# A change to a kernel

A Trainium2 kernel in raw Bass. Each change is traced through the code before it is run; then its result is given, and at the end why.

## The inputs

From the reference program:

~~~python
kernel_name = 'mk_gnn_resnorm_d2_gnn_r8_0cd9f9'
~~~

The reference program's inputs, by name, type and shape:

~~~text
x: float32 [12500, 128]
src: int32 [400000]
dst: int32 [400000]
edge_attr_64: float32 [400000, 64]
edge_weight: float32 [400000]
node_vec: float32 [12500]
L0_gnn_time_w: float32 [32]
L0_gnn_time_b: float32 [32]
L0_gnn_Wq: float32 [128, 128]
L0_gnn_bq: float32 [128]
L0_gnn_Wk: float32 [128, 128]
L0_gnn_bk: float32 [128]
L0_gnn_Wv: float32 [128, 128]
L0_gnn_bv: float32 [128]
L0_gnn_We: float32 [96, 128]
L0_gnn_Wskip: float32 [128, 128]
L0_gnn_bskip: float32 [128]
L1_gnn_W: float32 [128, 128]
L1_gnn_b: float32 [128]
~~~

## The kernel

This version passes the check below. Parts that the changes do not touch are left out, as marked.

~~~python
from contextlib import ExitStack
import numpy as np
import concourse.bass as bass
from concourse import mybir
F32 = mybir.dt.float32
I32 = mybir.dt.int32
BF16 = mybir.dt.bfloat16
ALU = mybir.AluOpType
ACT = mybir.ActivationFunctionType
AX = mybir.AxisListType
P = 128
G = 4
UNROLL0, UNROLL1 = 16, 8
ROUND = 8
BATCH = 2
# ... lines 16 to 31 left out
def build(nc, x, src, dst, attr, weight, node_vec, time_w, time_b, Wq, bq, Wk, bk, Wv, bv, We, Wskip, bskip, W1, b1, out):
    N, C = x.shape
    E, MSG = attr.shape
    TD = time_w.shape[0]
    HEADS, CH = 2, C // 2
    KV = 2 * C + 1
# ... lines 38 to 42 left out
    STEPS = -(-(ST + NB - 1) // UNROLL0) * UNROLL0
# ... lines 44 to 53 left out
    CHUNK = G * UNROLL1
# ... lines 55 to 64 left out
    assert UNROLL0 == 2 * ROUND and ROUND % BATCH == 0 and TILES == (ST - 1) * G + 1
    ctx = ExitStack()
    with ctx:
# ... lines 68 to 90 left out
        We1 = sb("We1", [TD + MSG, C])
        wrow = sb("wrow", [P, TD])
        brow = sb("brow", [P, TD])
# ... lines 94 to 104 left out
        VS = 2 * ROUND
# ... lines 106 to 113 left out
        vR = room(VS * G * HEADS * HB).rearrange("p (s g h c) -> p s g h c", s=VS, g=G, h=HEADS)
        base_of = room(STEPS)
        node_of = room(STEPS)
        turns = room(BATCH * G * TD).rearrange("p (b t) -> p b t", t=TD)
        wv = room(2 * G * HEADS * HB).rearrange("p (s g h c) -> p s g h c", s=2, g=G, h=HEADS)
        qb = room(QS * C).rearrange("p (s c) -> p s c", s=QS)
        took = room(VS * G * 4).rearrange("p (s g a) -> p s g a", s=VS, g=G)
# ... lines 121 to 126 left out
        before = sb("before", [P, 1])
# ... lines 128 to 131 left out
        KS = 8
        kv = sb("kv", [P, KS, G, KV])
        kv_flat = kv[:, :, :, :].rearrange("p s g c -> p (s g c)")
        idx = sb("idx", [P, KS, G], I32)
        feat = sb("feat", [P, KS, G, TD + MSG])
        feat_flat = feat[:, :, :, :].rearrange("p s g c -> p (s g c)")
# ... lines 138 to 144 left out
        featT = featT_all[0:TD + MSG, :, :]
        rel = sb("rel", [P, 2, BATCH * G])
        kve_all = sb("kve", [P, KS * G * C + 4])
# ... lines 148 to 172 left out
        RING_T = 8 * CHUNK
        ring_t = part(RING_T * 4).rearrange("p (t a) -> p t a", a=4)
        taken = part(KS * G * 4).rearrange("p (s g a) -> p s g a", s=KS, g=G)
        in_blk = part(G * P).bitcast(BF16).rearrange("p (k e) -> p k e", k=2)
        rel1 = part(KS * G // 2).bitcast(BF16).rearrange("p (s g) -> p s g", g=G)
        off1 = part(KS * G).rearrange("p (s g) -> p s g", g=G)
        seg_rel = part(2 * SEGMENT * 2).rearrange("p (h b a) -> p h b a", h=2, a=2)
        pick1 = part(2 * G).rearrange("p (s g) -> p s g", g=G)
        assert rest1[0] <= KS * G * KV
# ... lines 182 to 187 left out
        assert MT * 2 * (C + 1) <= KS * G * C + 4 and PER * (ENDS - BEGIN) <= KS * G * C + 4 and PER % MT == 0 and PER % RING1 == 0
        seg_oh = oh_all[:, RING1 * G * P:RING1 * G * P + SEG_OH * SEGMENT * 2 * P].rearrange("p (h b a n) -> p h b a n", h=SEG_OH, b=SEGMENT, a=2)
        assert MT == 4 * SEGMENT and UNROLL1 % (MT // SEGMENT) == 0
        blk_row = feat_flat[:, RING1 * 2 * P:RING1 * 2 * P + KS * G * P // 2].bitcast(BF16).rearrange("p (k e) -> p k e", k=KS)
# ... lines 192 to 246 left out
        featT_ps = banks[1][0:TD + MSG, :]
# ... lines 248 to 260 left out
        s_tdump, s_ndump, s_took, s_gather = sem("s_tdump"), sem("s_ndump"), sems("s_took", ROUND), sems("s_gather", KS)
        s_msg, s_q, s_bc, s_drow = sems("s_msg", KS), sems("s_q", QS), sems("s_bc", QS), sem("s_drow")
        s_oh, s_oht, s_rel0, s_pen, s_gap = sem("s_oh"), sem("s_oht"), sem("s_rel0"), sem("s_pen"), sem("s_gap")
        s_rel, s_arg, s_ang, s_enc, s_feat, s_featc = sem("s_rel"), sem("s_arg"), sem("s_ang"), sem("s_enc"), sem("s_feat"), sem("s_featc")
# ... lines 265 to 297 left out
        def wait(eng, s, value):
            if not isinstance(value, int) or value > 0:
                eng.wait_ge(s, value)
        class Step:
            def __init__(self, i, k, unroll=UNROLL0):
                self.i, self.k, self.unroll = i + k // unroll, k % unroll, unroll
                self.s = unroll * self.i + self.k
            def before(self, n):
                return self.s - n + 1
            def batch(self):
                return self.unroll // BATCH * self.i + self.k // BATCH
            def round(self):
                return self.unroll // ROUND * self.i + self.k // ROUND
            def use(self, slots):
                return self.unroll // slots * self.i + self.k // slots + 1
        LOOPS, LOOPS1 = STEPS // UNROLL0, STEPS1 // UNROLL1
        def Step1(i, k):
            return Step(i, k, UNROLL1)
        def exists(st, steps):
            return not isinstance(st.s, int) or 0 <= st.s < steps
        def encodings(st):
            k = st.k % KS
            return feat[:, k:k + BATCH, :, 0:TD].rearrange("p s g c -> p (s g) c")
        def at(i, k, *stages, steps=STEPS, unroll=UNROLL0):
            for stage_of, ahead in stages:
                if exists(Step(i, k + ahead, unroll), steps):
                    stage_of(Step(i, k + ahead, unroll))
        def first_of(k, ahead, n):
            return (k + ahead) % n == 0
# ... lines 327 to 332 stand in the diff
                body(i)
            body(LOOPS - 2)
            body(LOOPS - 1)
        def rounds(eng, body, loops=LOOPS):
            body(0)
            with near_loop(eng, 1, loops - 1) as i:
                body(i)
            body(loops - 1)
        def second(eng, body):
            body(-2, True, False)
            body(-1, True, False)
            body(0, True, False)
            with near_loop(eng, 1, BEGIN - 1) as i:
                body(i, True, False)
            body(BEGIN - 1, True, True)
            body(BEGIN, True, True)
            with near_loop(eng, BEGIN + 1, LOOPS1 - 1) as i:
                body(i, True, True)
            body(LOOPS1 - 1, True, True)
            body(LOOPS1 - 1, False, True)
            with near_loop(eng, LOOPS1, ENDS - 1) as i:
                body(i, False, True)
            body(ENDS - 1, False, True)
        def at1(i, k, *stages):
            for stage_of, ahead in stages:
                st = Step1(i, k + ahead)
                if exists(st, STEPS1):
# ... lines 360 to 393 left out
        def node_rounds(eng, body):
            body(0)
            with eng.Fori(1, FG // 2 - 1) as i:
                body(i)
            body(FG // 2 - 1)
# ... lines 399 to 418 left out
        def _(sp):
# ... lines 420 to 428 left out
            for j, (w, b) in enumerate(((Wq, bq), (Wskip, bskip), (Wk, bk), (Wv, bv))):
                sp.dma_start(W[:, j * C:(j + 1) * C], w).then_inc(s_load, 16)
                sp.dma_start(bias[:, j * C:(j + 1) * C], b.rearrange("(a c) -> a c", a=1).to_broadcast([P, C])).then_inc(s_load, 16)
            sp.dma_start(We1[:, :], We).then_inc(s_load, 16)
            for row, v in ((wrow, time_w), (brow, time_b)):
                sp.dma_start(row[:, :], v.rearrange("(a d) -> a d", a=1).to_broadcast([P, TD])).then_inc(s_load, 16)
            sp.dma_start(W1n[:, :], W1).then_inc(s_load, 16)
            sp.dma_start(b1b[:, :], b1.rearrange("(a c) -> a c", a=1).to_broadcast([P, C])).then_inc(s_load, 16)
# ... lines 437 to 489 left out
            def SpStep(i, k):
                return Step(i, k, ROUND)
            def parity(i):
                return i & 1 if isinstance(i, int) else within(sp.compute_val(i & 1), 1)
            def took_load(st, grp, half, landed=0, formed=0):
                wait(sp, s_took[st.k], landed)
                if st.k == 0:
                    wait(sp, s_rel0, formed)
                slot = half * ROUND + st.k
                if not isinstance(half, int):
                    slot = within(slot, VS - 1)
                sp.dma_start(took[:, bass.ds(slot, 1), :, :].rearrange("p s g a -> p (s g) a"),
                             tables_d[:, bass.ds(grp * G, G), :]).then_inc(s_took[st.k], 16)
            def step_load(st, half, other, landed, formed, freed, rows, walked):
                k, r, n = st.k, st.k % QS, 2 * st.k
                follows = exists(SpStep(st.i + 1, 0), STEPS)
                later, row, rest, blk = several(mybir.EngineType.SP, walk_i[0:1, k, :], E)
                later, grp = within(later, GROUPS - 1), within(blk * -1 + st.s, GROUPS - 1)
                row, rest, blk = within(row, E - P), within(rest, E - G * P), within(blk, NB - 1)
                if k == ROUND - 1 and follows:
                    sp.dma_start(walk_i[:, :, :], walk_d[bass.ds(ROUND * (st.i + 1), ROUND), :].rearrange("(o s) a -> o s a", o=1)).then_inc(s_steps, 16)
                if follows:
                    took_load(SpStep(st.i + 1, k), later, other, landed, formed)
                from_prev = nodes_d[bass.ds(grp * G * P, G * P + 1)].rearrange("(a n) -> a n", a=1).to_broadcast([2, G * P + 1])
                wait(sp, s_feat, st.before(KS))
                sp.dma_start(feat[:, k, 0, TD:TD + MSG], attr[bass.ds(row, P), :]).then_inc(s_msg[k], 16)
                sp.dma_start(feat[:, k, 1:G, TD:TD + MSG],
                             attr[P:E, :][bass.ds(rest, (G - 1) * P), :].rearrange("(g p) c -> p g c", p=P)).then_inc(s_msg[k], 16)
                wait(sp, s_oht, st.before(QS))
                sp.dma_start(node_row_of[:, r, :], nodes_d[1:1 + GROUPS * G * P][bass.ds(grp * (G * P), G * P)].rearrange("(a n) -> a n", a=1)
                             .to_broadcast([P, G * P])).then_inc(s_bc[r], 16)
                wait(sp, s_qg, st.before(QS))
                sp.dma_start(qb[:, r, :], q_d[bass.ds(blk * P, P), :]).then_inc(s_q[r], 16)
                if k == 0:
                    wait(sp, s_pen, freed)
# ... lines 525 to 531 stand in the diff
            def step_loads(i):
                half, other = parity(i), parity(i + 1)
                landed, formed, freed, rows, walked = (v if isinstance(i, int) else sp.compute_val(v) for v in (16 * (i + 1), i, i - 1, 16 * ROUND * i, 16 * (i + 2)))
                for k in range(ROUND):
                    step_load(SpStep(i, k), half, other, landed, formed, freed, rows, walked)
            for k in range(ROUND):
                blk = several(mybir.EngineType.SP, blk_i[0:1, k:k + 1], NB - 1)[0]
                took_load(SpStep(0, k), within(blk * -1 + k, GROUPS - 1), 0)
            rounds(sp, step_loads, STEPS // ROUND)
            sp.wait_ge(s_wv, STEPS)
            sp.wait_ge(s_acc, STEPS)
            def close0_load(g, k):
                sp.dma_start(as_blocks(f_in[k]), rows_of(xs_d, g)).then_inc(s_fin[k], 16)
            close0_load(0, 0)
            close0_load(1, 1)
            with sp.Fori(0, FG // 2 - 1) as i:
                for k in range(2):
                    sp.wait_ge(s_f[k], F_PARTS * i + 4)
                    close0_load(2 * i + k + 2, k)
            def chunk_load(m):
                at = (m & 7) * CHUNK
                if not isinstance(m, int):
                    at = within(sp.compute_val(at), 7 * CHUNK)
                if not isinstance(m, int) or m > 1:
                    sp.wait_ge(s_posw, UNROLL1 * (m - 1) + 1)
                sp.dma_start(ring_t[:, bass.ds(at, CHUNK), :], tables_d[:, bass.ds(m * CHUNK, CHUNK), :]).then_inc(s_chunk, 16)
            def row_load(st):
                wait(sp, s_inblk, st.before(KS))
                sp.dma_start(blk_row[0:NB, st.k, :], blk_d[bass.ds(st.s * (G * P), G * P)].rearrange("(a n) -> a n", a=1)
                             .to_broadcast([NB, G * P])).then_inc(s_msg[st.k], 16)
# ... lines 562 to 569 left out
            def loads1(i, pairs, segs):
                if segs and pairs:
                    done = 16 * G * (UNROLL1 // RING1) * (i - 1)
                    freed = Step1(i, ROWS_AHEAD).before(KS)
# ... lines 574 to 589 left out
            for n in range(KS):
# ... lines 591 to 593 left out
            for n in range(KS, ROWS_AHEAD):
# ... lines 595 to 605 left out
            for n in range(STEPS1, STEPS1 + ROWS_AHEAD - UNROLL1):
                sp.wait_ge(s_msg[n % KS], LOADED + 16 * (n // KS + 1))
            with near_loop(sp, LOOPS1, ENDS) as i:
                loads1(i, False, True)
            def close1_store(g, k):
                sp.wait_ge(s_fdone, FG + g + 1)
                sp.dma_start(rows_of(out, g), as_blocks(f_out[k])).then_inc(s_gout[k], 16)
            with sp.Fori(0, FG // 2 - 1) as i:
                for k in range(2):
                    close1_store(2 * i + k, k)
            close1_store(FG - 2, 0)
            sp.wait_ge(s_fdone, 2 * FG)
            sp.dma_start(out[full:full + (FB - 1) * P, :].rearrange("(j p) c -> p j c", p=P),
                         as_blocks(f_out[1])[:, 0:FB - 1, :]).then_inc(s_gout[1], 16)
            sp.dma_start(out[N - TAIL:N, :], as_blocks(f_out[1])[0:TAIL, FB - 1, :]).then_inc(s_gout[1], 16)
            sp.wait_ge(s_gout[0], 16 * (FG // 2))
            sp.wait_ge(s_gout[1], 16 * (FG // 2) + 16)
        @block.gpsimd
        def _(pool):
            pool.iota(icol_i[:, :], pattern=[[0, 1]], base=0, channel_multiplier=1).then_inc(s_iota, 1)
            pool.iota(istep_i[:, :], pattern=[[1, STEPS]], base=0, channel_multiplier=0).then_inc(s_iota, 1)
            for k in range(2):
                pool.wait_ge(s_nout[k], 48 * (FG // 2))
            def gather_stage(st):
                k, j = st.k % KS, st.k
                pool.wait_ge(s_took[j % ROUND], 16 * st.use(ROUND))
                wait(pool, s_kve, st.before(KS))
                pool.nop(nofuse=True)
# ... lines 634 to 658 stand in the diff
            pool.tensor_copy(ipair, ipair_i).then_inc(s_pair, 1)
            pool.wait_ge(s_pair, 2)
            pool.memset(acc1[:, :], 0.0).then_inc(s_acc1, 1)
            pool.wait_ge(s_acc1, 1)
            pool.wait_ge(s_base1, 1)
            pool.tensor_scalar(place1_i, base1[64:65, :], HEADS * HB / P, None, ALU.mult).then_inc(s_pair, 1)
            pool.wait_ge(s_pair, 3)
            pool.wait_ge(s_left, 2)
            pool.tensor_tensor(ipair[0:1, :], ipair[0:1, :], base1[0:1, :], ALU.subtract).then_inc(s_pair, 1)
            pool.wait_ge(s_pair, 4)
            pool.tensor_scalar(col1_i, ipair[0:1, :], 1.0 / P, None, ALU.mult).then_inc(s_tab1, 1)
            def scatters(i):
                for k in range(UNROLL1):
                    st = Step1(i, k)
                    pool.wait_ge(s_rows, st.s + 1)
                    pool.wait_ge(s_idx1, st.s + 1)
                    pool.nop(nofuse=True)
                    for g in range(G):
                        pool.indirect_dma_start(msg_d, bass.IndirectOffsetOnAxis(ap=idx[:, k, g:g + 1], axis=0),
                                                sum_ring[:, k % RING1, g, :], None).then_inc(s_scat[k % RING1], 16)
            rounds(pool, scatters, LOOPS1)
        @block.tensor
        def _(pe):
            pe.wait_ge(s_ident, 1)
            def table_round(j, k, n):
                pe.wait_ge(s_tc, j + 1)
                wait(pe, s_tw, j - 1)
# ... lines 686 to 692 left out
            for bank, (lo, hi) in zip(WALK_BANKS, chunks(TILES - 1)):
                pe.matmul(bank[:, 0:hi - lo], ident[:, P - 1:P].to_broadcast([P, P]), dst_t[:, lo:hi], start=True, stop=True).then_inc(s_last, 1)
# ... lines 695 to 736 left out
            def feat_stage(st):
                k = st.k % KS
                pe.wait_ge(s_msg[k], 32 * st.use(KS))
                pe.wait_ge(s_enc, st.batch() + 1)
                wait(pe, s_featc, st.s)
                for g in range(G):
                    op = pe.transpose(featT_ps[:, g * P:(g + 1) * P], feat[:, k, g, :], ident[:, :])
                op.then_inc(s_feat, 1)
# ... lines 745 to 773 left out
            def small_stage(st):
# ... lines 775 to 780 left out
                for a, terms in enumerate((((pm[:, end:end + 1], plus),), ((pen[:, 0:1], plus), (ms[:, 0:1], minus)), ((gap[:, end:end + 1], plus),),
                                           ((drow[:, st.k // ROUND, 1:2], plus),))):
                    for j, (col, by) in enumerate(terms):
                        op = pe.matmul(small_ps[:, a * ROWS:(a + 1) * ROWS], col.to_broadcast([ROWS, P]), by, start=(j == 0), stop=(j == len(terms) - 1))
# ... lines 785 to 792 left out
            def body(i):
                for k in range(UNROLL0):
                    if first_of(k, 5, ROUND):
                        at(i, k, (alphaT_stage, 5))
                    at(i, k, (feat_stage, 15), (sum_stage, 1), (q_stage, 14), (e_stage, 15))
                    if first_of(k, 5, ROUND):
                        at(i, k, (small_stage, 5))
                    if first_of(k, 4, ROUND):
                        at(i, k, (newT_stage, 4))
            pipeline(pe, body)
# ... lines 803 to 815 left out
            def row1_stage(st):
                pe.wait_ge(s_rel1, st.s + 1)
                wait(pe, s_woh, st.before(2))
                for g in range(G):
                    op = pe.matmul(banks[(1, 6)[st.k % 2]][:, g * P:(g + 1) * P], rel1[:, st.k, g:g + 1].to_broadcast([P, P]), ident_b[:, :],
# ... lines 821 to 860 left out
        def _(act):
            act.wait_ge(s_const, 2)
            def table_round(j, k, n):
# ... lines 864 to 866 left out
                act.activation(here[:, :, 0].bitcast(I32), found[:, :, 0], ACT.Copy)
                act.activation(here[:, :, 3], found[:, :, 0], ACT.Copy)
                op = act.activation(here[:, :, 1:3], found[:, :, 1:3], ACT.Copy)
                op.then_inc(s_tw, 1)
            table_rounds(act, table_round)
            act.wait_ge(s_lut, 1)
            act.activation(lu_t, banks[2][:, 0:NB], ACT.Copy).then_inc(s_luc, 1)
            act.wait_ge(s_w1t, 1)
            act.activation(W1T[:, :], banks[5][:, 0:C], ACT.Copy).then_inc(s_w1c, 1)
            def turned(i):
                for n in range(2 * FB):
                    b = 2 * FB * i + n
                    act.wait_ge(s_xt, b + 1)
                    wait(act, s_proj, b - 1)
                    act.activation(xT[:, n % 2, :], banks[n % 2][:, 0:P], ACT.Copy).then_inc(s_xtc, 1)
            node_rounds(act, turned)
            def weigh_stage(st):
                n = st.round()
                act.wait_ge(s_ex, n + 1)
                act.wait_ge(s_kve, st.s + 1)
                wait(act, s_agg, st.before(2))
                for g in range(G):
                    for h in range(HEADS):
                        op = act.activation(wv[:, st.k % 2, g, h, :], vR[:, st.k, g, h, :], ACT.Copy,
                                            scale=weights[:, st.k // ROUND, g, st.k % ROUND, h:h + 1])
                op.then_inc(s_wv, 1)
            def featc_stage(st):
                act.wait_ge(s_feat, st.s + 1)
                wait(act, s_e, st.before(2))
                act.activation(featT[:, st.k % 2, :], featT_ps, ACT.Copy).then_inc(s_featc, 1)
            def sine_stage(st):
# ... lines 898 to 903 stand in the diff
                wait(act, s_new, n)
                wait(act, s_small, n)
                act.activation(gap, drow[:, par, 1:G * P + 1], ACT.Identity, scale=-1.0, bias=drow[:, par, 0:1]).then_inc(s_gap, 1)
            def smallc_stage(st):
                n = st.round()
                act.wait_ge(s_small, n + 1)
                wait(act, s_first, n)
                act.activation(small[:, :, :].rearrange("p a r -> p (a r)"), small_ps, ACT.Copy).then_inc(s_smallc, 1)
            def exp_stage(st):
                n = st.round()
                act.wait_ge(s_shift, n + 1)
                wait(act, s_wv, ROUND * (n - 1))
                act.activation(weights[:, st.k // ROUND, :, :, :].rearrange("p g s h -> p (g s h)"), shifted[:, :], ACT.Exp, bias=zero[:, :]).then_inc(s_ex, 1)
            def dropx_stage(st):
                n = st.round()
                act.wait_ge(s_drop, n + 1)
                wait(act, s_keep, 3 * n)
# ... lines 921 to 927 stand in the diff
                    at(i, k, (featc_stage, 15), (weigh_stage, 2), *sines, *gaps, *exps, *smalls)
            act.wait_ge(s_const2, 1)
            act.wait_ge(s_load, 16 * N_LOADS)
            pipeline(act, body)
            def root0(i, k):
                act.wait_ge(s_f[k], F_PARTS * (i + 1) - 1)
                act.activation(std[:, k, :], mv[:, k, :, 1], ACT.Sqrt, bias=eps[:, :]).then_inc(s_fsq, 1)
            def close0(i):
                for k in range(2):
                    root0(i, k)
            close0(0)
            act.wait_ge(s_pblk, len(chunks(PAIRS)))
            for bank, (lo, hi) in zip(WALK_BANKS, chunks(PAIRS)):
                op = act.activation(base1[:, lo:hi], bank[:, 0:hi - lo], ACT.Copy, scale=float(P))
            op.then_inc(s_base1, 1)
            with act.Fori(1, FG // 2) as i:
                close0(i)
            act.wait_ge(s_pblk, len(chunks(PAIRS)) + len(chunks(SEGS)))
            for bank, (lo, hi) in zip(WALK_BANKS, chunks(SEGS)):
                op = act.activation(seg_base[:, lo:hi], bank[:, 0:hi - lo], ACT.Copy, scale=float(-P))
            op.then_inc(s_base1, 1)
            def posw_stage(st):
                act.wait_ge(s_rank, st.s + 1)
                if st.k == 0:
                    act.wait_ge(s_chunk, 16 * (st.i + 1))
                act.activation(ring_t[:, bass.ds(ring_of(st), G), 0], banks[(0, 7)[st.k % 2]][:, 0:G], ACT.Copy).then_inc(s_posw, 1)
            def take1(st):
                cols = values(mybir.EngineType.Activation, col1_i, st, COLS - 1)
                act.wait_ge(s_posw, st.s + 1)
                wait(act, s_idx1, st.before(KS))
                for g in range(G):
                    at = within(cols[g] & (RING_T - 1), RING_T - 1)
                    op = act.activation(taken[:, st.k, g, :], ring_t[:, bass.ds(at, 1), :].rearrange("p t a -> p (t a)"), ACT.Copy)
                op.then_inc(s_take1, 1)
            def rows_out(st):
                act.wait_ge(s_sum, st.s + 1)
                wait(act, s_scat[st.k % RING1], 16 * G * (st.use(RING1) - 1))
                for g in range(G):
                    act.activation(sum_ring[:, st.k % RING1, g, 0:C], banks[2 + st.k % 2][:, g * P:(g + 1) * P], ACT.Copy, scale=taken[:, st.k, g, 2:3])
                act.activation(sum_ring[:, st.k % RING1, :, C], taken[:, st.k, :, 3], ACT.Copy).then_inc(s_rows, 1)
            def off_stage(st):
                act.wait_ge(s_rel1, st.s + 1)
                wait(act, s_pick, st.before(KS))
# ... lines 971 to 990 left out
        def _(dve):
# ... lines 992 to 1011 left out
            dve.tensor_scalar(trash[:, :], irow[:, 0:RING1 * G], float(P), icol[:, 0:1], ALU.mult, ALU.add)
# ... lines 1013 to 1015 left out
            dve.tensor_scalar(minus_id[:, :], ident[0:ROWS, 0:ROWS], -1.0, None, ALU.mult)
# ... lines 1017 to 1025 left out
            dve.tensor_scalar(raw[:, 1, 0:NT * P], raw_i[:, 1, 0:NT * P], FAR, None, ALU.mult)
            dve.tensor_scalar(raw[0:TREST, 1, NT * P:RAW], raw_i[0:TREST, 1, NT * P:RAW], FAR, None, ALU.mult).then_inc(s_far, 1)
            whole, last = (slice(0, P), slice(0, NT * P)), (slice(0, TREST), slice(NT * P, RAW))
            for ps, es in (whole, last):
                op = dve.tensor_scalar(raw[ps, 0, es], raw_i[ps, 0, es], 1.0 / P, -(P - 1) / (2.0 * P), ALU.mult, ALU.add)
# ... lines 1031 to 1036 left out
            for ps, es in (whole, last):
                op = dve.tensor_scalar(row_blk[ps, es], raw[ps, 0, es], MAGIC, None, ALU.subtract)
            op.then_inc(s_hist, 1)
            dve.wait_ge(s_tw, NT + 1)
            dve.tensor_scalar(thr[:, :], icol[:, :], float(P), float(P), ALU.mult, ALU.add).then_inc(s_cmp, 1)
# ... lines 1042 to 1060 left out
            dve.tensor_tensor(istep[:, :], istep[:, :], base_was[:, :], ALU.subtract).then_inc(s_cmp, 1)
# ... lines 1062 to 1064 left out
            dve.tensor_scalar(walk_all[:, :, 1], istep[0:1, :], float(G * P), float(E - P), ALU.mult, ALU.min)
            dve.tensor_scalar(walk_all[:, :, 2], istep[0:1, :], float(G * P), float(E - G * P), ALU.mult, ALU.min)
            dve.tensor_scalar(base_was[:, :], base_was[:, :], float(P), None, ALU.mult).then_inc(s_tab, 1)
            dve.wait_ge(s_load, 16 * N_LOADS)
            dve.tensor_scalar(W[:, 0:C], W[:, 0:C], CH ** -0.5, None, ALU.mult)
            dve.tensor_scalar(bias[:, 0:C], bias[:, 0:C], CH ** -0.5, None, ALU.mult)
            dve.tensor_scalar(wrow[:, :], wrow[:, :], 0.5 / PI, None, ALU.mult)
            dve.tensor_scalar(brow[:, :], brow[:, :], 0.5 / PI, 0.25, ALU.mult, ALU.add).then_inc(s_const2, 1)
# ... lines 1073 to 1090 left out
            dve.tensor_scalar(at_pair[:, :], before1[:, :], icol[:, 0:1], float(P), ALU.add, ALU.mult)
            def halves(out, step, at):
                dve.wait_ge(s_hist, at)
                dve.tensor_scalar(out, out, MAGIC, None, ALU.add).then_inc(s_hist, 1)
                dve.wait_ge(s_hist, at + 1)
                dve.tensor_scalar(out, out, MAGIC, None, ALU.subtract).then_inc(s_hist, 1)
            dve.wait_ge(s_zero, 16 * (4 + -(-NT // PIECE)))
            dve.tensor_scalar(h_lo, srcf_t[:, 0:THIST], 1.0 / P, -(P - 1) / (2.0 * P), ALU.mult, ALU.add).then_inc(s_hist, 1)
            halves(h_lo, P, 4)
            dve.wait_ge(s_hist, 6)
            dve.tensor_scalar(h_hi, h_lo, 1.0 / 16, -7.5 / 16, ALU.mult, ALU.add).then_inc(s_hist, 1)
            halves(h_hi, 16, 7)
            dve.wait_ge(s_hist, 9)
            dve.scalar_tensor_tensor(out=h_lo, in0=h_hi, scalar=-16.0, in1=h_lo, op0=ALU.mult, op1=ALU.add).then_inc(s_hist, 1)
            dve.wait_ge(s_ndump, 16 * NDUMPS)
            dve.wait_ge(s_hist, 10)
            for j in range(H_CHUNKS):
                n = min(P, THIST - j * P)
                wait(dve, s_hmm, j - 1)
                dve.tensor_tensor(h_oh[j % 2][0][:, 0:n, :], h_lo[:, j * P:j * P + n].unsqueeze(2).to_broadcast([P, n, 16]),
                                  irow[:, 0:16].unsqueeze(1).to_broadcast([P, n, 16]), ALU.is_equal)
                dve.tensor_tensor(h_oh[j % 2][1][:, 0:n, :], h_hi[:, j * P:j * P + n].unsqueeze(2).to_broadcast([P, n, 7]),
                                  irow[:, 0:7].unsqueeze(1).to_broadcast([P, n, 7]), ALU.is_equal).then_inc(s_hoh, 1)
# ... lines 1114 to 1118 left out
            dve.tensor_tensor(h_diag, banks[2][:, 0:NT_R * 56].rearrange("p (r t h) -> p r t h", t=8, h=7),
                              h_t.unsqueeze(1).unsqueeze(3).to_broadcast([P, NT_R, 8, 7]), ALU.mult).then_inc(s_hist, 1)
# ... lines 1121 to 1123 left out
            dve.tensor_tensor(h_wide.rearrange("p (n l) -> p n l", l=16), h_sum.rearrange("p r h -> p (r h)").unsqueeze(2).to_broadcast([P, NT_R * 7, 16]),
                              h_l.unsqueeze(1).to_broadcast([P, NT_R * 7, 16]), ALU.mult).then_inc(s_hoh, 1)
# ... lines 1126 to 1131 left out
            own = ident[:, 0:BINS].unsqueeze(1).to_broadcast([P, NT_R, BINS])
            for r in range(NT_R):
                op = dve.tensor_tensor_scan(t_cum[:, r, :], ones[:, 0:BINS], t_cnt[:, r, :], 0.0, ALU.mult, ALU.add)
            op.then_inc(s_hist, 1)
            dve.tensor_tensor(t_mine2, t_cnt, own, ALU.mult).then_inc(s_hist, 1)
            dve.wait_ge(s_hist, 16)
            dve.tensor_tensor(t_mine, t_cum, own, ALU.mult)
            dve.tensor_reduce(h_own, t_mine2, AX.X, ALU.add).then_inc(s_hist, 1)
            dve.wait_ge(s_hist, 17)
            dve.tensor_reduce(h_col, t_mine, AX.X, ALU.add).then_inc(s_hist, 1)
            dve.wait_ge(s_hist, 18)
            dve.tensor_tensor(h_ex, h_col, h_own, ALU.subtract).then_inc(s_hist, 1)
            dve.wait_ge(s_hist, 19)
            dve.tensor_tensor(h_ex[:, 1:NT_R], h_ex[:, 1:NT_R], h_col[:, 0:NT_R - 1], ALU.subtract).then_inc(s_hist, 1)
            dve.wait_ge(s_hist, 20)
            for r, (first, _, _, _) in enumerate(TURNS):
                m = first // CHUNK
                dve.tensor_scalar(jump[:, m:m + 1], h_ex[:, r:r + 1], float(TURNS[r - 1][1] * P) if r else -1.0, None, ALU.add)
            dve.tensor_scalar(h_col, h_col, 1.0 / 256, -127.5 / 256, ALU.mult, ALU.add).then_inc(s_hist, 1)
            halves(h_col, 256, 21)
            dve.wait_ge(s_hist, 23)
            for r in range(NT_R):
                op = dve.tensor_scalar(at_seg[:, r:r + 1], h_col[:, r:r + 1], float(-(-TURNS[r][1] // 2) - 1), icol[:, 0:1], ALU.min, ALU.add)
            op.then_inc(s_hist, 1)
            dve.wait_ge(s_hist, 24)
            dve.tensor_scalar(at_seg[:, :], at_seg[:, :], float(P), None, ALU.mult)
            dve.wait_ge(s_tdump, 16)
            dve.memset(vR[:, :, :, :, CH], 1.0)
            dve.tensor_copy(base_of[:, :], base_was)
# ... lines 1161 to 1166 stand in the diff
                    done = ANG * st.batch()
                    if n:
                        dve.wait_ge(s_ang, done + n)
                    else:
                        dve.wait_ge(s_arg, st.batch() + 1)
                    if n == 0:
                        op = dve.tensor_tensor(a, a, brow[:, :].unsqueeze(1).to_broadcast([P, BATCH * G, TD]), ALU.add)
                    elif n == 1:
                        wait(dve, s_ang, done)
                        op = dve.tensor_scalar(t, a, MAGIC, None, ALU.add)
                    else:
                        op = dve.scalar_tensor_tensor(out=a, in0=t, scalar=MAGIC, in1=a, op0=ALU.subtract, op1=ALU.subtract)
                    op.then_inc(s_ang, 1)
                return stage_of
            def ve_stage(st):
                wait(dve, s_wv, st.before(VS))
                dve.wait_ge(s_e, st.s + 1)
                dve.tensor_tensor(vR[:, st.k, :, :, 0:CH], kv[:, st.k % KS, :, C:2 * C].rearrange("p g (h c) -> p g h c", h=HEADS),
                                  e_ps[st.k % 2][:, :].rearrange("p (g h c) -> p g h c", g=G, h=HEADS), ALU.add)
            def ke_stage(st):
                wait(dve, s_prod, st.before(2))
                dve.tensor_tensor(kR[:, st.k % 2, :, :], kv[:, st.k % KS, :, 0:C],
                                  e_ps[st.k % 2][:, :].rearrange("p (g c) -> p g c", g=G), ALU.add).then_inc(s_kve, 1)
            def onehotT_stage(st):
                r = st.k % QS
                dve.wait_ge(s_bc[r], 16 * st.use(QS))
                wait(dve, s_qg, st.before(QS))
                dve.tensor_scalar(ohT[:, r, :], node_row_of[:, r, :], node_of[:, bass.ds(st.s, 1)], None, ALU.is_equal).then_inc(s_oht, 1)
            def product_stage(st):
# ... lines 1196 to 1198 left out
                dve.tensor_tensor(prod[:, st.k % 2, :], kR[:, st.k % 2, :, :].rearrange("p g c -> p (g c)"), q_ps[st.k % 2][:, :], ALU.mult).then_inc(s_prod, 1)
# ... lines 1200 to 1205 left out
            def rel0_stage(st):
# ... lines 1207 to 1210 left out
                dve.tensor_tensor(rel0[:, par, :, :], took[:, st.k:st.k + ROUND, :, 1],
                                  base_of[:, bass.ds(st.s, ROUND)].unsqueeze(2).to_broadcast([P, ROUND, G]), ALU.subtract).then_inc(s_rel0, 1)
            def onehot_stage(st):
                dve.wait_ge(s_rel0, st.round() + 1)
                wait(dve, s_agg, st.before(QS))
                dve.tensor_tensor(oh[:, st.k % QS, :, :], irow[:, :].unsqueeze(1).to_broadcast([P, G, P]),
                                  rel0[:, st.k // ROUND, st.k % ROUND, :].unsqueeze(2).to_broadcast([P, G, P]), ALU.is_equal).then_inc(s_oh, 1)
            def pen_stage(st):
# ... lines 1219 to 1222 left out
                dve.tensor_tensor(pen[:, 0:G * P], drow[:, par, 0:G * P], drow[:, par, 1:G * P + 1], ALU.subtract).then_inc(s_pen, 1)
# ... lines 1224 to 1251 left out
            def first_stage(st):
# ... lines 1253 to 1255 left out
                dve.tensor_tensor(is_first[:, :].rearrange("p (s h) -> p s h", h=HEADS), of_heads(3),
                                  node_of[:, bass.ds(st.s, ROUND)].unsqueeze(2).to_broadcast([P, ROUND, HEADS]), ALU.is_equal).then_inc(s_first, 1)
            def col_stage(st):
# ... lines 1259 to 1261 left out
                dve.tensor_tensor_reduce(run_junk[:, :], before_of(st)[0:ROWS, :, :].rearrange("p s h -> p (s h)"), ident[0:ROWS, 0:ROWS], 1.0, 0.0,
                                         ALU.mult, ALU.add, run_col[:, :]).then_inc(s_col, 1)
# ... lines 1264 to 1274 left out
            def shift_stage(st):
# ... lines 1276 to 1278 left out
                dve.tensor_tensor(shifted[:, :], alpha[:, st.k // ROUND, :, :, :].rearrange("p g s h -> p (g s h)"), mT_ps, ALU.subtract).then_inc(s_shift, 1)
            def keep_part(j):
                def stage_of(st):
                    n, par = st.round(), st.k // ROUND
                    if j == 0:
                        dve.wait_ge(s_dropx, n + 1)
                        op = dve.tensor_scalar(drop[:, :], drop[:, :], 1.0, 1.0, ALU.min, ALU.subtract)
                    elif j == 1:
                        dve.wait_ge(s_keep, 3 * n + 1)
                        dve.wait_ge(s_first, n + 1)
                        op = dve.tensor_tensor(drop[:, :], drop[:, :], is_first[:, :], ALU.mult)
                    else:
                        dve.wait_ge(s_keep, 3 * n + 2)
                        wait(dve, s_acc, ROUND * (n - 1))
                        op = dve.tensor_scalar(keep[:, par, :], drop[:, :], 1.0, None, ALU.add)
                    op.then_inc(s_keep, 1)
                return stage_of
            def sum_stage(st):
                k, n = st.k, HEADS * (st.k % ROUND)
                blk = blocks[k]
                dve.wait_ge(s_agg, st.s + 1)
                dve.wait_ge(s_keep, 3 * (st.round() + 1))
                wait(dve, s_acc, st.s)
                for h in range(HEADS):
                    here = acc[:, bass.ds(blk * (HEADS * HB) + h * HB, HB)]
                    op = dve.scalar_tensor_tensor(out=here, in0=here, scalar=keep[:, k // ROUND, n + h:n + h + 1], in1=agg_ps[k % 2][:, h * HB:(h + 1) * HB],
                                                  op0=ALU.mult, op1=ALU.add)
                op.then_inc(s_acc, 1)
            blocks = {}
            def block_stage(st):
                blocks[st.k] = several(mybir.EngineType.DVE, blk_i[0:1, bass.ds(st.s, 1)], NB - 1)[0]
            def body(i):
                for k in range(UNROLL0):
# ... lines 1312 to 1317 stand in the diff
                       (sum_stage, 0), *once(8, pen_stage), *once(2, keep_part(0), keep_part(1), keep_part(2)))
            pipeline(dve, body)
            dve.wait_ge(s_acc, STEPS)
            def close0(i):
                for k in range(2):
                    dve.tensor_scalar(den[:, k, :], sums_of(2 * i + k)[:, :, CH], 1e-16, None, ALU.add).then_inc(s_f[k], 1)
                for k in range(2):
                    dve.wait_ge(s_f[k], F_PARTS * i + 1)
                    dve.reciprocal(rden[:, k, :], den[:, k, :]).then_inc(s_f[k], 1)
                for k in range(2):
                    dve.wait_ge(s_f[k], F_PARTS * i + 2)
                    dve.tensor_tensor(f_y[k].rearrange("p (j c) -> p j c", c=CH), sums_of(2 * i + k)[:, :, 0:CH],
                                      rden[:, k, :].unsqueeze(2).to_broadcast([P, FB * HEADS, CH]), ALU.mult).then_inc(s_f[k], 1)
                for k in range(2):
                    dve.wait_ge(s_f[k], F_PARTS * i + 3)
                    dve.wait_ge(s_fin[k], 16 * i + 16)
                    dve.tensor_tensor(f_y[k], f_y[k], f_in[k], ALU.add).then_inc(s_f[k], 1)
                for k in range(2):
                    dve.wait_ge(s_f[k], F_PARTS * i + 4)
                    for j in range(FB):
                        op = dve.bn_stats(stats[:, k, j, :], as_blocks(f_y[k])[:, j, :])
                    op.then_inc(s_f[k], 1)
                for k in range(2):
                    dve.wait_ge(s_f[k], F_PARTS * i + 5)
                    dve.nop(nofuse=True)
                    for j in range(FB):
                        op = dve.bn_aggr(mv[:, k, j, :], stats[:, k, j, :])
                    op.then_inc(s_f[k], 1)
# ... lines 1346 to 1348 left out
                for k in range(2):
                    dve.wait_ge(s_f[k], F_PARTS * i + 7)
                    for j in range(FB):
                        op = dve.tensor_scalar(h_of(2 * i + k)[:, j, :], as_blocks(f_y[k])[:, j, :], mv[:, k, j, 0:1], rstd[:, k, j:j + 1],
                                               ALU.subtract, ALU.mult)
# ... lines 1354 to 1364 left out
            def in_blk_stage(st):
                dve.wait_ge(s_msg[st.k], LOADED + 16 * st.use(KS))
# ... lines 1367 to 1372 left out
            def count_stage(st):
# ... lines 1374 to 1381 left out
                dve.tensor_tensor_scan(ranks[0:NB, st.k % 2, :], ones[0:NB, 0:1].to_broadcast([NB, G * P]), in_blk[0:NB, st.k % 2, :], since,
                                       ALU.mult, ALU.add).then_inc(s_carry, 1)
            def found_stage(st):
                dve.wait_ge(s_carry, st.s + st.i + 1)
                wait(dve, s_rank, st.before(4))
                dve.tensor_tensor(found1[st.k % 4][0:NB, :], ranks[0:NB, st.k % 2, :], in_blk[0:NB, st.k % 2, :], ALU.mult).then_inc(s_pos, 1)
            def rel_stage(st):
                dve.wait_ge(s_take1, st.s + 1)
                dve.tensor_tensor(rel1[:, st.k, :], taken[:, st.k, :, 1], base1[:, bass.ds(G * st.s, G)], ALU.subtract).then_inc(s_rel1, 1)
# ... lines 1391 to 1394 left out
            def pick_stage(st):
# ... lines 1396 to 1398 left out
                dve.scalar_tensor_tensor(out=pick1[:, st.k % 2, :], in0=off1[:, st.k, :], scalar=(P / 2.0) ** 2, in1=trash[:, r:r + G],
                                         op0=ALU.is_gt, op1=ALU.mult).then_inc(s_pick, 1)
# ... lines 1401 to 1408 left out
            def seg_rels(sg):
# ... lines 1410 to 1412 left out
                dve.tensor_tensor(seg_rel[:, sg.half, :, :], mt[:, b:b + SEGMENT, :, C],
                                  seg_base[:, bass.ds(sg.q, SEGMENT)].unsqueeze(2).to_broadcast([P, SEGMENT, 2]), ALU.add).then_inc(s_srel, 1)
            def seg_onehots(sg):
                dve.wait_ge(s_srel, sg.n + 1)
                wait(dve, s_sagg, sg.n - SEG_OH + 1)
                dve.tensor_tensor(seg_oh[:, sg.half, :, :, :].rearrange("p b a n -> p (b a) n"), irow[:, :].unsqueeze(1).to_broadcast([P, 2 * SEGMENT, P]),
                                  seg_rel[:, sg.half, :, :].rearrange("p b a -> p (b a)").unsqueeze(2).to_broadcast([P, 2 * SEGMENT, P]),
# ... lines 1420 to 1453 left out
            dve.tensor_scalar(seg_blk_i[0:1, 0:SEGS], seg_base[32:33, 0:SEGS], -1.0 / P, None, ALU.mult)
# ... lines 1455 to 1462 left out
            def products(g, i, k):
                yb, xin = as_blocks(f_y[k]), h_of(g)
                dve.tensor_tensor(xin, xin, b1b[:, :].unsqueeze(1).to_broadcast([P, FB, C]), ALU.add).then_inc(s_gb, 1)
# ... lines 1466 to 1479 left out
            def normalize(g, i, k):
# ... lines 1481 to 1485 left out
                for j in range(FB):
                    op = dve.tensor_scalar(as_blocks(f_out[k])[:, j, :], as_blocks(f_y[k])[:, j, :], mv[:, k, j, 0:1], rstd[:, k, j:j + 1],
                                           ALU.subtract, ALU.mult)
# ... lines 1489 to 1517 left out
~~~

## The check

Each version is built for the chip and then run in the instruction-level simulator with its race detector on. The run must end, and the outputs must be finite and agree with the reference within bounds. A version can fail by a data race, a semaphore race, a deadlock, NaN or inf, wrong values, a read of memory that it has not written, or a refusal by the build. The simulator fills memory that was never written with NaN and refuses most reads of bytes that still belong to an earlier tile.

## Change 1, to the kernel above

~~~diff
--- before.py
+++ after.py
@@ -327,6 +327,7 @@
         def near_loop(eng, lo, hi):
             return nc.Fori(lo, hi, engines=(eng.engine,), hint_back_edge=True, head_slot={eng.engine: 0})
         def pipeline(eng, body):
+            body(-2)
             body(-1)
             body(0)
             with near_loop(eng, 1, LOOPS - 2) as i:
@@ -525,7 +526,7 @@
                     wait(sp, s_gap, freed)
                     wait(sp, s_drow, rows)
                 if k % BATCH == BATCH - 1:
-                    wait(sp, s_arg, SpStep(st.i, k + 1 + ROUND).batch() - VS // BATCH + 1)
+                    wait(sp, s_rel, SpStep(st.i, k + 1 + ROUND).batch() - VS // BATCH + 1)
                 if k == ROUND - 1 and follows:
                     sp.wait_ge(s_steps, walked)
                 sp.dma_start(drow[n:n + 2, bass.ds(half, 1), :].rearrange("p k e -> p (k e)"), from_prev).then_inc(s_drow, 16)
@@ -634,25 +635,10 @@
                 for g in range(G):
                     pool.indirect_dma_start(kv[:, k, g, :], None, kv_d,
                                             bass.IndirectOffsetOnAxis(ap=took[:, j, g, 0:1].bitcast(I32), axis=0)).then_inc(s_gather[k], 16)
-            def arg_stage(st):
-                k = st.k % KS
-                for j in range(BATCH):
-                    pool.wait_ge(s_gather[k + j], 16 * G * (UNROLL0 // KS * st.i + st.k // KS + 1))
-                r = st.k // BATCH % 2
-                wait(pool, s_arg, st.batch() - 1)
-                pool.tensor_tensor(rel[:, r, :].rearrange("p (s g) -> p s g", g=G), kv[:, k:k + BATCH, :, 2 * C],
-                                   took[:, st.k:st.k + BATCH, :, 2], ALU.subtract).then_inc(s_rel, 1)
-                pool.wait_ge(s_rel, st.batch() + 1)
-                wait(pool, s_feat, st.s + BATCH - KS)
-                pool.tensor_tensor(encodings(st), rel[:, r, :].unsqueeze(2).to_broadcast([P, BATCH * G, TD]),
-                                   wrow[:, :].unsqueeze(1).to_broadcast([P, BATCH * G, TD]), ALU.mult).then_inc(s_arg, 1)
             def gathers(i):
                 for k in range(UNROLL0):
                     at(i, k, (gather_stage, 0))
-                    if k % BATCH == 0:
-                        at(i, k, (arg_stage, -BATCH))
             rounds(pool, gathers)
-            arg_stage(Step(LOOPS - 1, UNROLL0 - BATCH))
             pool.wait_ge(s_acc, STEPS)
             pool.iota(ipair_i, pattern=[[P, PAIRS]], base=0, channel_multiplier=0).then_inc(s_pair, 1)
             pool.wait_ge(s_pair, 1)
@@ -898,6 +884,14 @@
                 act.wait_ge(s_ang, ANG * (st.batch() + 1))
                 enc = encodings(st)
                 act.activation(enc, enc, ACT.Sin, bias=zero[:, :], scale=-2.0 * PI_BELOW).then_inc(s_enc, 1)
+            def arg_stage(st):
+                k = st.k % KS
+                act.wait_ge(s_rel, st.batch() + 1)
+                wait(act, s_feat, st.s + BATCH - KS)
+                for j in range(BATCH):
+                    for g in range(G):
+                        op = act.activation(feat[:, k + j, g, 0:TD], wrow[:, :], ACT.Copy, scale=rel[:, st.k // BATCH % 2, j * G + g:j * G + g + 1])
+                op.then_inc(s_arg, 1)
             def gap_stage(st):
                 n, par = st.round(), st.k // ROUND
                 act.wait_ge(s_drow, 16 * ROUND * (n + 1))
@@ -921,7 +915,7 @@
                 act.activation(drop[:, :], drop[:, :], ACT.Exp, bias=zero[:, :]).then_inc(s_dropx, 1)
             def body(i):
                 for k in range(UNROLL0):
-                    sines = [(sine_stage, 16)] if k % BATCH == 0 else []
+                    sines = [(sine_stage, 16)] if k % BATCH == 0 else [(arg_stage, 17)]
                     gaps = [(gap_stage, 7)] if first_of(k, 7, ROUND) else []
                     smalls = [(smallc_stage, 5)] if first_of(k, 5, ROUND) else []
                     exps = [(exp_stage, 3), (dropx_stage, 3)] if first_of(k, 3, ROUND) else []
@@ -1161,6 +1155,14 @@
             dve.tensor_scalar(node_of[:, :], base_was, icol[:, 0:1], FAR, ALU.add, ALU.mult).then_inc(s_tab, 1)
             dve.wait_ge(s_tab, 2)
             dve.memset(acc[:, :], 0.0)
+            def rel_stage0(st):
+                k = st.k % KS
+                for j in range(BATCH):
+                    dve.wait_ge(s_gather[k + j], 16 * G * (UNROLL0 // KS * st.i + st.k // KS + 1))
+                r = st.k // BATCH % 2
+                wait(dve, s_arg, st.batch() - 1)
+                dve.tensor_tensor(rel[:, r, :].rearrange("p (s g) -> p s g", g=G), kv[:, k:k + BATCH, :, 2 * C],
+                                  took[:, st.k:st.k + BATCH, :, 2], ALU.subtract).then_inc(s_rel, 1)
             def angle(n):
                 def stage_of(st):
                     a, t = encodings(st), turns[:, :, :]
@@ -1312,6 +1314,8 @@
                     turn = [[(angle(n), 16)] if k % BATCH == 0 else [] for n in range(ANG)]
                     def once(ahead, *stages):
                         return [(stage_of, ahead) for stage_of in stages] if first_of(k, ahead, ROUND) else []
+                    if k % BATCH == 0:
+                        at(i, k, (rel_stage0, 18))
                     at(i, k, *turn[0], (ve_stage, 14), *turn[1], (ke_stage, 14), *turn[2], (block_stage, 0), *once(5, forward_stage),
                        (onehotT_stage, 15), *once(5, backward_stage), (product_stage, 13), *once(4, run_stage, first_stage),
                        (onehot_stage, 2), *once(11, rel0_stage), *once(4, col_stage, drop_stage), (alpha_stage, 13), *once(4, new_stage), *once(3, shift_stage),
~~~

### Trace

1. The diff, in order.
   - `pipeline` gains `body(-2)` for every engine that calls it: PE, ACT and DVE in the printed lines.
   - SP's guard on `took` slots moves from `s_arg` to `s_rel`, with the same value.
   - Pool loses `arg_stage` (the subtraction into `rel`, the product into `feat`, and their waits), its calls and the trailing call.
   - ACT gains `arg_stage`: eight Copy activations from `wrow` into `feat`, scaled by `rel`, incrementing `s_arg`, at 17 ahead in odd k.
   - DVE gains `rel_stage0`: `kv` minus `took` into `rel`, incrementing `s_rel`, at 18 ahead in even k.

2. Does `body(-2)` run anything it should not? `Step(-2, k + ahead)` has s = -32 + k + ahead, and `exists` demands `0 <= st.s`. Ahead 16 with k=15 gives -1, so no old stage runs. `rel_stage0` at k=14 gives s=0, and `arg_stage` at k=15 gives s=0. Thus each new stage starts with batch 0. The printed PE, ACT and DVE bodies put all stages through `at`.

3. Is every batch covered once? In `body(-1)`, DVE k=0,2,..,14 gives s=2,4,..,16. `body(0)` continues with 18..32. A middle trip i covers 16i+18..16i+32. The last loop trip is i=LOOPS-3, whose top is 16(LOOPS-1), a real step. `body(LOOPS-2)` reaches 16·LOOPS-2 at k=12, and k=14 fails `exists`. `body(LOOPS-1)` emits neither stage. ACT with 17 and odd k covers the same steps. The symbolic step `Step(i, 32)` becomes i+2, k=0, so parity and slots stay static.

4. Is `rel` safe with two slots? DVE writes slot `st.k // BATCH % 2` after `wait(dve, s_arg, st.batch() - 1)`. Batch 2 therefore needs `s_arg` 1, so ACT has finished batch 0 on that slot. Batch 9 (s=18, k=2, slot 1) needs 8, meaning batch 7, its slot's former owner. ACT reads after `s_rel >= batch + 1`. The increment sits on the last of eight in-order activations, so it covers their reads and writes.

5. Do shapes and values match? `rel` was `(s g)`; ACT takes column `j * G + g` and writes `feat[:, k + j, g, 0:TD]`, the same order as `encodings`. Copy with a `[P,1]` fp32 scale in SBUF computes scale times input, as the Trainium skill's "ScalarE: Activation LUTs" gives. The product rel·wrow is unchanged in fp32. `wrow` is scaled by DVE before `s_const2`, and ACT waits `s_const2` and all `s_load` before its pipeline. The bytes are written before the first read.

6. Who orders `feat`? Slots k and k+1 last served steps s-8 and s-7; `wait(act, s_feat, st.s + BATCH - KS)` is s-6, which counts both transposes. For s=8 the value is 2. The attribute DMAs write the other columns. `angle(0)` waits `s_arg >= batch + 1`, and the sine on ACT waits all of `s_ang`, so no same-engine read follows without a semaphore between.

7. Who orders the reads of `kv` and `took` on DVE? For s=8 the waits are on `s_gather[0]` and `s_gather[1]` with 64·(2·0+1+1)=128, both full. Pool issued those gathers after waiting `s_took`, so the table rows have landed too. Pool's next write of the `kv` slot waits `s_kve >= s - 7`; step s-8's `ke_stage` is issued on DVE after its `rel_stage0` (14 ahead against 18). The skill calls VectorE's queue strict FIFO, and that later completion covers the earlier read. It also keeps the next gather's increments away from a wait not yet passed.

8. Is SP's changed guard enough? After SP step 15 the value is batch(24)-8+1=5. Step 16 then loads `took` for step 24, slot 8, last used by step 8 in batch 4. `s_rel >= 5` says DVE has read batch 4. Gathers for steps 8 and 9 used those indices too, and DVE waited for both. ACT never reads `took`, so `s_arg` is no longer needed. The other reader, `rel0_stage`, stays under `s_rel0`.

9. Could DVE wait for a gather that needs DVE itself? At slot t it wants gathers t+18 and t+19. The second needs `s_kve >= t + 12`; DVE slots below t have issued ke through t+13, count t+14. The first tight case, t=-10 with s=8, needs kve 2, formed at t=-14 and -13. SP must reach step t+11 to load `took` for t+19. Its preceding steps ask `s_feat` up to t+3 and `s_oht` up to t+11-QS, while DVE has issued t+15 of the latter. `s_rel0` asks rounds whose stage stood 11 ahead, and `s_pen` rounds two back. All are behind slot t.

10. Could ACT, DVE and PE close a cycle? DVE's `angle(0)` at slot t needs arg of step t+16, which ACT issues at slot t-1. Before it there stand featc(t+14) and weigh(t+1). featc needs PE's feat(t+14), at PE slot t-1, whose encoding came from ACT slot t-2 or earlier. PE slot t-2 needs printed DVE work at slots up to t-2: oneshots, products, new. weigh(t+1) needs agg(t-1), at PE slot t-2. ACT's arg wait on feat for s=t+16 is t+10, far behind PE's t+14. The chain descends each time. The wait lines of `e_stage`, `q_stage` and `sum_stage` on PE are left out, so their part rests on the visible pairings.

11. Does the removed Pool work leave a wait short? `s_rel` keeps one incrementing engine, and so does `s_arg`; final counts are STEPS/2 each. Pool's tail still begins at `s_acc >= STEPS`, and SP's `ring_t` loads over the `kv` bytes follow its `s_acc` wait. DVE's `rel_stage0` precedes all of that. The names `rel0_stage`, `rel_stage` and `rel_stage0` are distinct.

12. Are operands legal? All are SBUF fp32, with full 128 partitions from partition 0. The column stride of `kv[..., 2 * C]` was already a plain pattern, and neither engine is barred from SBUF. Register demand of the two new symbolic gather waits on DVE cannot be totalled from the printed lines.

13. Weighing: no fault was found. The riskiest access is DVE's read of `kv` and `took` 18 steps ahead, closed by the `s_gather` waits, by `s_kve` behind it in DVE order, and by SP's wait on `s_rel`. Remaining doubt lies in left-out PE waits and register use. The forecast is that the version passes.

Verdict before the run: it passes the check (chance of passing: 88 in 100).

### Result

The version passed the check. It also gave the right result on a Trainium2 chip.

## Why change 1 passed

A near version deadlocked:

~~~text
DeadlockException: Deadlock detected!
simulate(): machine quiescent with 45 timeline(s) still parked — deadlock:
  core 0 I-10067: parked on SemWait { wait: SyncWait { sync_type: semaphore, id: 169, ant_name: Some("s_ang"), wait_mode: sem_ge_imm, wait_value: Some(3), wait_reg: None }, receive_overhead_ns: 8 }
  core 0 I-15717: parked on SemWait { wait: SyncWait { sync_type: semaphore, id: 168, ant_name: Some("s_arg"), wait_mode: sem_ge_imm, wait_value: Some(1), wait_reg: None }, receive_overhead_ns: 7 }
[cut]
~~~

From that version to this one:

~~~diff
--- before.py
+++ after.py
@@ -328,4 +328,5 @@
             return nc.Fori(lo, hi, engines=(eng.engine,), hint_back_edge=True, head_slot={eng.engine: 0})
         def pipeline(eng, body):
+            body(-2)
             body(-1)
             body(0)
~~~

The easiest place to break was the pipeline fill. The rule comes from the code: a stage `ahead` of its slot runs for step 0 only if the bodies start early enough. In `body(-1)` slots begin at -16, so an ahead of 16 reaches step 0 at k=0. `rel_stage0` is 18 ahead and `arg_stage` 17, so their batch 0 belongs to slots -18 and -17. Only `body(-2)` has those, at k=14 and k=15; its other stages fail `0 <= st.s`.

Without that line, batch 0 is never formed. DVE at k=0 of `body(-1)` runs `rel_stage0` for s=2, then `angle(0)` for s=0 waits `s_arg` for 1. ACT at k=0 enters `sine_stage` for s=0 and waits `s_ang` for ANG·1, which the message shows as 3. Its first `arg_stage` stands behind, at k=1. The two printed parks, `s_arg` 1 and `s_ang` 3, match these waits; the instruction ids are likely theirs. Even past the sine, ACT would want `s_rel` 2 for s=2 while DVE had given 1.

With `body(-2)`, `s_rel` and `s_arg` count batches from 0. Slot reuse is held by `wait(dve, s_arg, st.batch() - 1)`, by the `s_gather` waits, and by SP's wait on `s_rel` before a `took` slot is reloaded.

The trace in hindsight. The forecast was right. Step 2 decided it: -32+14+18 and -32+15+17 both give 0, and ahead 16 at k=15 gives -1. Step 3 carried the coverage to the last trips, and step 10 placed arg of step t+16 one ACT slot before `angle(0)` needs it. The near run stalls at exactly that handover.

Step 9 did not count SP's new `s_rel` guard among the waits that might close a cycle, though step 8 covered its safety. Step 10 rested partly on left-out PE wait lines, and step 12 left DVE register use open. The passing build and run settle both doubts for this version; the chip result was right too.

To carry over. When a stage is added further ahead than any existing one in an unrolled pipeline, compute the slot that must form its step 0 and check that the prologue reaches that slot; when work moves between engines, recount its slot-reuse waits as well.
